# A change to a kernel

A Trainium2 kernel in raw Bass. Each change is traced through the code before it is run; then its result is given, and at the end why.

## The inputs

From the reference program:

~~~python
kernel_name = 'mk_dlrm_tower_d1_rec_r8_5430c8'
~~~

The reference program's inputs, by name, type and shape:

~~~text
dense_ctx: float32 [512, 16]
ids: int32 [512, 39]
tbl_0: float32 [1250, 16]
tbl_1: float32 [1250, 16]
tbl_2: float32 [1000, 16]
tbl_3: float32 [12500, 16]
tbl_4: float32 [125000, 16]
tbl_5: float32 [1250, 16]
tbl_6: float32 [1000, 16]
tbl_7: float32 [12500, 16]
tbl_8: float32 [12500, 16]
tbl_9: float32 [125000, 16]
tbl_10: float32 [125000, 16]
tbl_11: float32 [125000, 16]
tbl_12: float32 [12500, 16]
tbl_13: float32 [125000, 16]
tbl_14: float32 [1250, 16]
tbl_15: float32 [1250, 16]
tbl_16: float32 [1000, 16]
tbl_17: float32 [125000, 16]
tbl_18: float32 [1000, 16]
tbl_19: float32 [1250, 16]
tbl_20: float32 [12500, 16]
tbl_21: float32 [125000, 16]
tbl_22: float32 [1000, 16]
tbl_23: float32 [125000, 16]
tbl_24: float32 [1000, 16]
tbl_25: float32 [12500, 16]
tbl_26: float32 [1000, 16]
tbl_27: float32 [1000, 16]
tbl_28: float32 [12500, 16]
tbl_29: float32 [1250, 16]
tbl_30: float32 [1250, 16]
tbl_31: float32 [125000, 16]
tbl_32: float32 [1000, 16]
tbl_33: float32 [1000, 16]
tbl_34: float32 [1250, 16]
tbl_35: float32 [1250, 16]
tbl_36: float32 [1000, 16]
tbl_37: float32 [1250, 16]
tbl_38: float32 [1250, 16]
W_top1: float32 [400, 512]
b_top1: float32 [512]
W_top2: float32 [512, 256]
b_top2: float32 [256]
W_top3: float32 [256, 1]
L0_rec_W0: float32 [128, 1521]
L0_rec_b0: float32 [128]
L0_rec_W1: float32 [128, 4992]
L0_rec_b1: float32 [128]
L0_rec_W2: float32 [128, 4992]
L0_rec_b2: float32 [128]
~~~

## The kernel

This version passes the check below. Parts that the changes do not touch are left out, as marked.

~~~python
import concourse.bass as bass
from concourse import mybir
from contextlib import ExitStack
import numpy as np
F32 = mybir.dt.float32
F32R = mybir.dt.float32r
I32 = mybir.dt.int32
ALU = mybir.AluOpType
ACT = mybir.ActivationFunctionType
AX = mybir.AxisListType
VOCAB = [1250, 1250, 1000, 12500, 125000, 1250, 1000, 12500, 12500, 125000, 125000, 125000, 12500,
         125000, 1250, 1250, 1000, 125000, 1000, 1250, 12500, 125000, 1000, 125000, 1000, 12500, 1000,
         1000, 12500, 1250, 1250, 125000, 1000, 1000, 1250, 1250, 1000, 1250, 1250]
B, NF, D, H = 512, 39, 16, 128
CTX = 16
T1, T2 = 512, 256
P = 128
TB = P // D
TG = 4
GB = TB * TG
NG = B // GB
NJ = 40
PG = 2
# ... lines 24 to 38 stand in the diff
D_SLOTS, V_SLOTS, G_SLOTS = ([k for k in range(NBK) if KIND[k] == x] for x in "DVG")
assert len(V_SLOTS) == 3 and len(G_SLOTS) == 3 and LAST4 in G_SLOTS[0:2]
N_ACT = len(V_SLOTS) + len(G_SLOTS)
STEPS = [(5, 5), (6, 6), (7, 7), (9, 9), ('V', 9), ('G', 9), ('A', 9), ('F', 9), ('H', 9)]
DONE, n = {}, 0
for what, _ in STEPS:
# ... lines 45 to 96 stand in the diff
            return es.enter_context(nc.sbuf_tensor(name, shape, dt))
        def pb(name):
            return es.enter_context(nc.psum_tensor(name, [P, 512], F32))
        def sem(name):
# ... lines 101 to 114 stand in the diff
        sv = [scaled[:, i, :] for i in range(3)]
        sg = [scaled[:, 3 + i, :] for i in range(3)]
        gsum = [scaled[:, 6 + i, :] for i in range(2)]
        acc = sb("acc", [P, 512])
        acc_b = sb("acc_b", [P, 512])
        x2 = sb("x2", [P, 2, H])
        rows = [sb("rows", [P, QF, D]), sb("rows_second", [P, QF, D])]
# ... lines 122 to 128 stand in the diff
        first_sb = sb("first_sb", [P, QF], I32)
        idx = sb("idx", [P, 2, QF], I32)
        ident = sb("ident", [P, P])
        bmask = sb("bmask", [P, TB])
# ... lines 133 to 163 stand in the diff
        s_gadd = sem("s_gadd")
        s_chain = sem("s_chain")
        s_outer = sem("s_outer")
        s_outer_sb = sem("s_outer_sb")
        s_w2 = sem("s_w2")
# ... lines 169 to 175 left out
        s_h1ps = sem("s_h1ps")
        s_h1 = sem("s_h1")
        s_h2ps = sem("s_h2ps")
        s_h2 = sem("s_h2")
        s_yps = sem("s_yps")
# ... lines 181 to 238 stand in the diff
        @block.sync
        def _(sp):
            sp.dma_start(ids_sb[:, :], ids).then_inc(s_ids, 16)
            sp.dma_start(first_sb[:, :], first_row).then_inc(s_ids, 16)
            sp.dma_start(ident[:, :], ident_in).then_inc(s_const, 16)
            sp.dma_start(bmask[:, :], bmask_in).then_inc(s_const, 16)
            sp.dma_start(bias[:, 0:1], b0).then_inc(s_const, 16)
            sp.dma_start(bias[:, 1:2], b2).then_inc(s_const, 16)
            sp.dma_start(bias[:, 4:8], bt1).then_inc(s_const, 16)
            sp.dma_start(bias[:, 8:10], bt2).then_inc(s_const, 16)
            sp.dma_start(bias[:, 10:12], wt3).then_inc(s_const, 16)
            sp.dma_start(sg[G_SLOTS.index(LAST4)][:, 3 * H:4 * H], b1.broadcast_to((P, H))).then_inc(s_const, 16)
# ... lines 251 to 258 stand in the diff
            sp.dma_start(wt2_sb, wt2).then_inc(s_top, 16)
            sp.dma_start(ctx_sb[:, :], ctx_t).then_inc(s_top, 16)
            sp.wait_ge(s_ysb, 1)
            sp.dma_start(out, acc[0:1, 0:B]).then_inc(s_out, 16)
# ... lines 263 to 280 stand in the diff
                if k < 4:
                    for i in range(4):
# ... lines 283 to 292 stand in the diff
                        last = nc.tensor.transpose(
                            ps[:, t * 2 * HALF1:t * 2 * HALF1 + HALF1 + QF],
# ... lines 295 to 321 stand in the diff
                pe.wait_ge(s_chain, count(g, TG * CHAIN, (t + 1) * CHAIN))
                pe.wait_ge(s_embd, n + 1)
                if not (isinstance(n, int) and n == 0):
                    pe.wait_ge(s_outer_sb, n)
                nc.tensor.matmul(ps_g[:, 0:TB * NJ], x2[:, t % 2, :],
                                 embd[:, :, :].rearrange("p b j -> p (b j)"),
                                 start=True, stop=True).then_inc(s_outer, 1)
# ... lines 329 to 349 stand in the diff
                        pe.wait_ge(s_x1, count(g, 2, 1))
                    if not (first and s < YB):
                        tb, kb = divmod((s - YB) % NS, NBK)
                        gb = g if s >= YB else g - 1
                        if KIND[kb] == "D":
                            pe.wait_ge(s_chain, count(gb, TG * CHAIN, tb * CHAIN + DONE[kb]))
                        else:
                            n = sum(KIND[i] != "D" for i in range(kb + 1))
                            pe.wait_ge(s_scaled, count(gb, TG * N_ACT, tb * N_ACT + n))
                    f, m = fields_of(k)
                    o = y[s % YB][:, 0:m * H]
                    if first and t == 0:
                        pe.wait_ge(s_w1lo, k + 1)
                    hi = x1_hi[:, par, t * P:(t + 1) * P]
                    lo = x1_lo[:, par, t * P:(t + 1) * P]
                    nc.tensor.matmul(o, hi, w_hi[:, f * H:(f + m) * H], start=True, stop=False)
# ... lines 366 to 382 stand in the diff
                body(pair * 2 + 2, 0)
            body(NG - 1, 1, last=True)
            def h1_early(m):
                c = slice(m * P, (m + 1) * P)
                nc.tensor.matmul(h1_ps[m][:, :], wt1_sb[:, 0, c], x_sum0, start=True, stop=False)
# ... lines 388 to 399 stand in the diff
            for m in range(4):
                nc.tensor.matmul(h1_ps[m][:, :], wt1_sb[:, 1, m * P:(m + 1) * P], outer[:, NF, :],
                                 start=False, stop=False)
            def fields3(j, half, start=False, stop=False):
                pe.wait_ge(s_w2lo, j + 3)
# ... lines 405 to 421 left out
            for m in range(2):
                for c in range(4):
                    pe.wait_ge(s_h1, c + 1)
                    last = nc.tensor.matmul(h2_ps[m][:, :], wt2_sb[:, c, m * P:(m + 1) * P], scaled[:, c, :],
                                            start=(c == 0), stop=(c == 3))
                last.then_inc(s_h2ps, 1)
            for c in range(2):
                pe.wait_ge(s_h2, c + 1)
                last = nc.tensor.matmul(ps_g[0:1, :], bias[:, 10 + c:11 + c], scaled[:, 6 + c, :],
                                        start=(c == 0), stop=(c == 1))
# ... lines 432 to 461 stand in the diff
                if y_before is not None:
# ... lines 463 to 470 stand in the diff
                nc.scalar.copy(outer[:, :, bass.ds(n * TB, TB)],
                               ps_g[:, 0:TB * NJ].rearrange("p (b j) -> p j b", b=TB)).then_inc(s_outer_sb, 1)
# ... lines 473 to 492 stand in the diff
                        outer_out(g if t else g - 1, (t - 1) % TG)
# ... lines 494 to 500 stand in the diff
                    if KIND[k] == "V":
                        v = V_SLOTS.index(k)
                        dst = sv[v]
                        if not fresh:
                            after = DONE[D_SLOTS[0]] if v == 0 else DONE["V"]
                            act.wait_ge(s_chain, count(g, TG * CHAIN, (t - 1) * CHAIN + after))
                    else:
                        v = G_SLOTS.index(k)
                        dst = sg[v]
                        if not fresh:
                            act.wait_ge(s_gadd, count(g, TG * 2, (t - 1) * 2 + (1 if v < 2 else 2)))
                    for i in range(m):
                        last_i = nc.scalar.mul(dst[:, i * H:(i + 1) * H], y[s % YB][:, i * H:(i + 1) * H],
                                               embs[:, par, t, f + i:f + i + 1])
# ... lines 515 to 533 stand in the diff
                body(pair * 2 + 1, 1)
                body(pair * 2 + 2, 0)
            act.wait_ge(s_x1, 2 * NG)
            nc.scalar.activation(x_sum0, z0[:, :], ACT.Identity, bias=b0x, scale=1.0).then_inc(s_z, 1)
            body(NG - 1, 1, last=True)
            outer_out(NG - 1, TG - 1)
            def high3(j, half, free=None):
# ... lines 541 to 543 left out
                nc.scalar.copy(w2_hi_flat[:, c], w2_raw[:, bass.ds(j * H, 3 * H)]).then_inc(s_w2hi, 1)
                for i in range(3):
                    nc.scalar.copy(o_hi[3 * half + i],
                                   outer_flat[:, bass.ds((j + i) * B, B)]).then_inc(s_ohi, 1)
            act.wait_ge(s_w2, 16)
            act.wait_ge(s_l0, NCH * NG)
            act.wait_ge(s_outer_sb, NG * TG)
            act.wait_ge(s_y, NS * NG)
# ... lines 552 to 557 left out
            act.wait_ge(s_l2, NF)
            nc.scalar.activation(x_sum2, ps_x1[:, :], ACT.Identity, bias=b2x, scale=1.0).then_inc(s_z, 1)
            for m in range(4):
                act.wait_ge(s_h1ps, m + 1)
                nc.scalar.activation(scaled[:, m, :], h1_ps[m][:, :], ACT.Relu, bias=bias[:, 4 + m:5 + m],
                                     scale=1.0).then_inc(s_h1, 1)
            for m in range(2):
                act.wait_ge(s_h2ps, m + 1)
                nc.scalar.activation(scaled[:, 6 + m, :], h2_ps[m][:, :], ACT.Relu, bias=bias[:, 8 + m:9 + m],
# ... lines 567 to 589 stand in the diff
                                               in1=x1_hi[:, par, :].bitcast(F32), op0=ALU.add,
                                               op1=ALU.subtract).then_inc(s_x1, 1)
                nc.vector.reduce_sum(z0[:, bass.ds(g1 * GB, GB)],
                                     ps_x1[:, :].rearrange("p (b d) -> p b d", d=D),
                                     axis=AX.X).then_inc(s_x1, 1)
            def body(g, par, first=False, last=False):
                for s in range(NS):
                    t, k = divmod(s, NBK)
                    base = t * CHAIN
                    def chained(n):
# ... lines 600 to 612 stand in the diff
                            bank = y[(t * NBK + step) % YB]
                            dve.wait_ge(s_y, count(g, NS, t * NBK + step + 1))
                            start = step == D_SLOTS[0]
                            if start:
                                a = sum(KIND[i] != "D" for i in range(V_SLOTS[0] + 1))
                                dve.wait_ge(s_scaled, count(g, TG * N_ACT, t * N_ACT + a))
                            for i in range(m):
# ... lines 620 to 624 left out
                                nc.vector.scalar_tensor_tensor(
                                    out=acc[:, b], in0=bank[:, b], scalar=embs[:, par, t, f + i:f + i + 1],
                                    in1=sv[0][:, b] if start else acc[:, b],
                                    op0=ALU.mult, op1=ALU.add).then_inc(s_chain, 1)
                        elif step == "V":
                            a = sum(KIND[i] != "D" for i in range(V_SLOTS[2] + 1))
                            dve.wait_ge(s_scaled, count(g, TG * N_ACT, t * N_ACT + a))
                            chained(0)
                            nc.vector.tensor_tensor(acc_b[:, :], sv[1], sv[2], ALU.add).then_inc(s_chain, 1)
                        elif step == "G":
                            dve.wait_ge(s_gadd, count(g, TG * 2, t * 2 + 2))
                            chained(DONE["V"])
                            nc.vector.tensor_tensor(acc_b[:, :], acc_b[:, :], gsum[1],
                                                    ALU.add).then_inc(s_chain, 1)
                        elif step == "A":
                            chained(DONE["G"])
                            nc.vector.tensor_tensor(acc[:, :], acc[:, :], acc_b[:, :],
                                                    ALU.add).then_inc(s_chain, 1)
                        elif step == "F":
                            chained(DONE["A"])
                            nc.vector.tensor_tensor(acc_b[:, 0:256], acc[:, 0:256], acc[:, 256:512],
                                                    ALU.add).then_inc(s_chain, 1)
                        else:
                            chained(DONE["F"])
                            tile_before = count(g, TG, t - 1)
                            if not (isinstance(tile_before, int) and tile_before <= 0):
# ... lines 651 to 661 stand in the diff
                nc.vector.tensor_tensor(w_lo[:, c], w1_raw[:, c], w_hi[:, c].bitcast(F32),
# ... lines 663 to 685 stand in the diff
                body(pair * 2 + 2, 0)
            body(NG - 1, 1, last=True)
            def low3(j, half):
                for i in range(3):
                    dve.wait_ge(s_ohi, j + (i + 1))
                    nc.vector.tensor_tensor(o_lo[3 * half + i], outer_flat[:, bass.ds((j + i) * B, B)],
                                            o_hi[3 * half + i].bitcast(F32), ALU.subtract).then_inc(s_olo, 1)
# ... lines 693 to 697 left out
        def _(pool):
            def row_numbers(at, buffer):
                pool.sem_inc(s_pool_passed)
                nc.gpsimd.tensor_tensor(idx[:, buffer, :], ids_sb[:, bass.ds(at, QF)], first_sb[:, :],
                                        ALU.add).then_inc(s_idx, 2)
            def gather(buffer, i):
# ... lines 704 to 706 left out
                ).then_inc(s_rows[buffer], 16)
            def block_diagonal(g, par, t):
# ... lines 709 to 711 left out
                nc.gpsimd.tensor_tensor(embd[:, :, :],
                                        embs[:, par, t, :].unsqueeze(1).broadcast_to((P, TB, NJ)),
                                        bmask[:, :].unsqueeze(2).broadcast_to((P, TB, NJ)),
                                        ALU.mult).then_inc(s_embd, 1)
            def add(g, t, which, first):
                slot = G_SLOTS[which + 1]
                a = sum(KIND[i] != "D" for i in range(slot + 1))
                pool.wait_ge(s_scaled, count(g, TG * N_ACT, t * N_ACT + a))
                if which == 0:
                    if not (first and t == 0):
                        pool.wait_ge(s_gadd, count(g, TG * 2, t * 2))
                    nc.gpsimd.tensor_tensor(gsum[0], sg[0], sg[1], ALU.add).then_inc(s_gadd, 1)
                else:
                    pool.wait_ge(s_gadd, count(g, TG * 2, t * 2 + 1))
                    if not (first and t == 0):
# ... lines 727 to 733 stand in the diff
                        block_diagonal(g, par, i)
                    elif what == "add":
                        add(g, i // 2, i % 2, first)
                    elif last:
                        continue
# ... lines 739 to 763 stand in the diff
                body(pair * 2 + 1, 1)
                body(pair * 2 + 2, 0)
            body(NG - 1, 1, last=True)
            pool.wait_ge(s_rows[0], 16 * QF * (NIDX // PG - 1) - 16 * (QF - N_EVEN))
            def weights3(j, half, threes):
                c = slice(3 * half * H, 3 * (half + 1) * H)
                pool.wait_ge(s_w2hi, threes)
                pool.sem_inc(s_pool_passed)
                nc.gpsimd.tensor_tensor(w2_lo_flat[:, c], w2_raw[:, bass.ds(j * H, 3 * H)],
                                        w2_hi_flat[:, c].bitcast(F32), ALU.subtract).then_inc(s_w2lo, 3)
# ... lines 774 to 777 left out
def _layout(inputs):
# ... lines 779 to 782 left out
    ids = ids.reshape(NIDX // PG, GB2, 2, QF).transpose(2, 1, 0, 3).reshape(P, NIDX // PG * QF)
    first = np.zeros(NJ, np.int32)
    first[0:NF] = np.cumsum([0] + VOCAB[:-1])
    first_row = np.repeat(first.reshape(2, 1, QF), GB2, axis=1).reshape(P, QF)
# ... lines 787 to 802 stand in the diff
        return w.reshape(H, NF, H).transpose(2, 1, 0).reshape(H, NF * H)
    return [
        ("table", table), ("ids_g", ids), ("first_row", first_row), ("ident_c", ident), ("bmask_c", bmask),
        ("w0a", chunks(w0a, NCH).reshape(P, NCH * H)), ("w0b", chunks(w0b, NCH).reshape(P, NCH * H)),
# ... lines 807 to 814 left out
def kernel(**inputs):
    import concourse.bacc as bacc
    from concourse.bass_utils import run_bass_kernel_spmd
    nc = bacc.Bacc("TRN2", target_bir_lowering=False, num_devices=1)
    arrays, args = {}, []
    for name, a in _layout(inputs):
        a = np.ascontiguousarray(a)
# ... lines 822 to 827 stand in the diff
~~~

## The check

Each version is built for the chip and then run in the instruction-level simulator with its race detector on. The run must end, and the outputs must be finite and agree with the reference within bounds. A version can fail by a data race, a semaphore race, a deadlock, NaN or inf, wrong values, a read of memory that it has not written, or a refusal by the build. The simulator fills memory that was never written with NaN and refuses most reads of bytes that still belong to an earlier tile. The race detector takes semaphore waits and drains, with what follows from them, as order. Queue order serves between TensorE's matmuls and transposes, except in the row-tile case below; on another engine it does not order a compute instruction's write after an earlier compute instruction's read, whatever the distance. It also counts as data races, when nothing orders them, two engines on one PSUM bank and 32-partition quadrant, reads included; two matmuls from different row tiles of one tiling mode into one bank and quadrant; and two Pool instructions in which different Q7 cores both read or both write the same 16 partitions, the cores being counted from each operand's start partition. A wait on an engine's compute instruction covers its earlier compute instructions. Most reads of SBUF or PSUM bytes last written under another tensor's name are refused, padding included.

## Change 1, to the kernel above

~~~diff
--- before.py
+++ after.py
@@ -24,15 +24,15 @@
 GB2 = PG * GB
 QF = NJ // 2
 HALF1 = 32
+NSH = 3
 NCH = 7
-FBLOCKS = [(0, 7), (7, 7), (14, 7), (21, 6), (27, 6), (33, 6)]
-BLOCK_PAIRS = [m * (NF - a) for a, m in FBLOCKS]
-BLOCK_ENDS = [sum(BLOCK_PAIRS[:i + 1]) for i in range(len(FBLOCKS))]
-NPAIR = BLOCK_ENDS[-1]
-assert (NCH - 1) * P < NPAIR <= NCH * P
+PP = NF * NSH
+XROWS = 2 * NF - 20
+XBASE = [17 - NSH * c for c in range(NCH - 1)] + [0]
+SHIFTS = [[19 - base - r for r in range(NSH)] for base in XBASE]
 NBK = 10
 NS = TG * NBK
-YB = 4
+YB = 5
 KIND = "GGVVGDDDVD"
 FIELDS4 = [2, 9, 3, 1, 0, 4, 5, 6, 7, 8]
 LAST4 = FIELDS4.index(9)
@@ -45,52 +45,32 @@
     n += 4 if what in D_SLOTS else 1
     DONE[what] = n
 CHAIN = n
-T_AT = {0: 4, 1: 8, 2: 10, 3: 17, 4: 20, 5: 28, 6: 28}
-M_AT = {0: 8, 1: 15, 2: 18, 3: 22, 4: 27, 5: 33, 6: 33}
-E_AT = {0: 0, 1: 2, 2: 5, 3: 9, 4: 16}
-PE_AT = {(what, i): slot for what, at in (("T", T_AT), ("E", E_AT), ("M", M_AT)) for i, slot in at.items()}
-COPY_AT = 5
-E4_ODD = 0
+E_AT = {4: 7, 0: 10, 1: 12, 2: 15, 3: 18}
+M_AT = {0: 9, 1: 13, 2: 16, 3: 20, 4: 24, 5: 28, 6: 32}
 ACT_LEAD = 1
-DVE_LAG = 1
-X1_ACT, X1_DVE = 33, 35
-N_EVEN = 10
-POOL_BOTH = {("diagonal", t): t * NBK + [8.1, 8.1, 8.1, 8.1][t] for t in range(TG)}
-POOL_BOTH |= {("add", 2 * t + w): t * NBK + [5.5, 7.5][w] for t in range(TG) for w in range(2)}
-GATHER_EVEN = [11, 12, 12, 13, 16, 20, 20, 26, 33, 35]
-GATHER_ODD = [2, 5, 5, 6, 8, 21, 21, 23, 23, 24]
-PAIRS_EVEN, PAIRS_ODD = [22.9, 26, 30, 30], [10, 15, 28, 36.9]
-POOL_AT = [POOL_BOTH | {("gather", i): GATHER_EVEN[i] for i in range(N_EVEN)}
-           | {("pairs", t): PAIRS_EVEN[t] for t in range(TG)},
-           POOL_BOTH | {("gather", N_EVEN + i): GATHER_ODD[i] for i in range(QF - N_EVEN)}
-           | {("pairs", t): PAIRS_ODD[t] for t in range(TG)}]
-def extras(shift=0, kinds="TEM"):
-    at = {}
-    for (what, i), s in sorted(PE_AT.items(), key=lambda x: x[1]):
-        if what in kinds:
-            at.setdefault(max(0, s + shift), []).append((what, i))
-    return at
-def with_extras(shift, kinds):
-    even = extras(shift, kinds)
-    odd = {s: [e for e in es if e[0] != "E"] for s, es in even.items()}
-    if "E" in kinds:
-        odd.setdefault(max(0, E4_ODD + shift), []).insert(0, ("E", 4))
-    return [even, odd]
-PE_EXTRA, ACT_EXTRA, DVE_EXTRA = with_extras(0, "TEM"), with_extras(-ACT_LEAD, "TE"), with_extras(DVE_LAG, "T")
+X1_ACT, X1_DVE = 34, 36
 G_SLOT = 7
 G_ACT = 7
-UNITS = [[e for s in range(NS) for e in extra.get(s, []) if e[0] in "TE"] for extra in PE_EXTRA]
-NU = [len(units) for units in UNITS]
-assert NU[0] % 2 == 0 and NU[1] % 2 == 0
-PRO = [("E", k, 0) for k in range(5)] + [("T", 0, 0), ("T", 1, 0), ("E", 4, 1)]
-PRO += [("T", c, 0) for c in range(2, NCH)]
-PRO_UNITS = [(what, i) for what, i, _ in PRO]
-NPU = len(PRO_UNITS)
+POOL_BOTH = {("diagonal", t): t * NBK + 8.1 for t in range(TG)}
+POOL_BOTH |= {("add", 2 * t + w): t * NBK + [5.5, 7.5][w] for t in range(TG) for w in range(2)}
+POOL_BOTH |= {("product", c): M_AT[c] - 5.1 for c in range(NCH)}
+N_EVEN = 10
+GATHER_EVEN = [19, 20, 22, 23, 26, 30, 31, 34, 37, 39]
+GATHER_ODD = [0, 2, 3, 5, 9, 13, 16, 20, 22, 26]
+POOL_AT = [POOL_BOTH | {("gather", i): GATHER_EVEN[i] for i in range(N_EVEN)},
+           POOL_BOTH | {("gather", N_EVEN + i): GATHER_ODD[i] for i in range(QF - N_EVEN)}]
+EVEN_E = [4, 0, 1, 2, 3]
+ODD_E = [4]
 NIDX = NG + 2 * PG
+def units(par):
+    return EVEN_E if par == 0 else ODD_E
+def pe_extra(s, par):
+    es = [("E", i) for i in units(par) if E_AT[i] == s]
+    return es + [("M", c) for c in range(NCH) if M_AT[c] == s]
 def count(g, per_group, within):
     return g * per_group + within
 def build(nc, table, ids, first_row, ident_in, bmask_in, w0a, w0b, w1, w2, b0, b1, b2,
-          wt1, wt1c, bt1, wt2, bt2, wt3, ctx_t, out):
+          wt1, wt1c, bt1, wt2, bt2, wt3, ctx_t, xt, out):
     es = ExitStack()
     with es:
         def sb(name, shape, dt=F32):
@@ -101,14 +81,12 @@
             return es.enter_context(nc.semaphore(name))
         w_hi = sb("w_hi", [P, NF * H], F32R)
         w_lo = sb("w_lo", [P, NF * H], F32R)
-        w0_hi = sb("w0_hi", [P, NCH, H], F32R)
-        w0_lo = sb("w0_lo", [P, NCH, H], F32R)
+        w0s = sb("w0s", [P, NCH, H])
         outer = sb("outer", [P, NJ, B])
         outer_flat = outer[:, :, :].rearrange("p j b -> p (j b)")
-        pairs = sb("pairs", [P, 2, TG, NPAIR])
-        pairs_flat = pairs[:, :, :, :].rearrange("p a t n -> p (a t n)")
-        pt_hi = sb("pt_hi", [P, 2, 512], F32R)
-        pt_lo = sb("pt_lo", [P, 2, 512], F32R)
+        xa = sb("xa", [P, 2, 512])
+        xb = sb("xb", [P, 2, NCH, 512])
+        xb_flat = xb[:, :, :, :].rearrange("p a c n -> p (a c n)")
         x1_hi = sb("x1_hi", [P, 2, 512], F32R)
         x1_lo = sb("x1_lo", [P, 2, 512], F32R)
         scaled = sb("scaled", [P, 8, 512])
@@ -122,7 +100,6 @@
         emb_t = sb("emb_t", [P, GB2, D])
         emb_t_flat = emb_t[:, :, :].rearrange("p b d -> p (b d)")
         ctx_sb = sb("ctx_sb", [CTX, B])
-        emb = sb("emb", [P, 2, TG, NJ])
         embs = sb("embs", [P, 2, TG, NJ])
         embd = sb("embd", [P, TB, NJ])
         ids_sb = sb("ids_sb", [P, NIDX // PG * QF], I32)
@@ -133,31 +110,28 @@
         z0 = sb("z0", [P, B])
         bias = sb("bias", [P, 16])
         y = [pb(f"y{i}") for i in range(YB)]
-        scr = [pb(f"scr{i}") for i in range(2)]
+        scr = pb("scr")
         ps_x1 = pb("ps_x1")
         ps_g = pb("ps_g")
         s_ids = sem("s_ids")
         s_const = sem("s_const")
         s_w0 = sem("s_w0")
         s_w1 = sem("s_w1")
-        s_w0sum = sem("s_w0sum")
-        s_w0hi = sem("s_w0hi")
-        s_w0lo = sem("s_w0lo")
         s_w1hi = sem("s_w1hi")
         s_w1lo = sem("s_w1lo")
-        s_ones = sem("s_ones")
         s_idx = sem("s_idx")
         s_rows = [sem("s_rows"), sem("s_rows_second")]
         s_zero = sem("s_zero")
         s_unit = sem("s_unit")
         s_unit_act = sem("s_unit_act")
-        s_lo = sem("s_lo")
-        s_pairs = sem("s_pairs")
-        s_block = sem("s_block")
+        s_w0sum = sem("s_w0sum")
+        s_xt = sem("s_xt")
+        s_ab = [[sem(f"s_ab{par}_{c}") for c in range(NCH)] for par in range(2)]
+        s_prod = sem("s_prod")
+        s_prod_first = sem("s_prod_first")
         s_l0 = sem("s_l0")
         s_x1hi = sem("s_x1hi")
         s_x1 = sem("s_x1")
-        s_embs = sem("s_embs")
         s_embd = sem("s_embd")
         s_y = sem("s_y")
         s_scaled = sem("s_scaled")
@@ -181,58 +155,37 @@
         s_ysb = sem("s_ysb")
         s_out = sem("s_out")
         s_pe_passed = sem("s_pe_passed")
+        s_sp_passed = sem("s_sp_passed")
         s_pool_passed = sem("s_pool_passed")
-        w2_raw = pairs_flat[:, 0:NF * H]
-        wt1_sb = pairs_flat[:, NF * H:NF * H + 3 * T1].rearrange("p (c n) -> p c n", c=3)
-        wt1c_sb = pairs_flat[0:CTX, NF * H + 3 * T1:NF * H + 4 * T1]
+        w2_raw = xb_flat[:, 0:NF * H]
+        wt1_sb = xb_flat[:, NF * H:NF * H + 3 * T1].rearrange("p (c n) -> p c n", c=3)
+        wt1c_sb = xb_flat[0:CTX, NF * H + 3 * T1:NF * H + 4 * T1]
         wt2_sb = emb_t_flat[:, 0:4 * T2].rearrange("p (c n) -> p c n", c=4)
         w1_raw = outer_flat[:, 0:NF * H]
         w0a_raw = outer_flat[:, NF * H:NF * H + NCH * H]
         w0b_raw = outer_flat[:, NF * H + NCH * H:NF * H + 2 * NCH * H]
-        w0s = outer_flat[:, NF * H + 2 * NCH * H:NF * H + 3 * NCH * H]
-        w0_hi_f = w0_hi[:, :, :].rearrange("p c h -> p (c h)")
-        w0_lo_f = w0_lo[:, :, :].rearrange("p c h -> p (c h)")
+        w0s_f = w0s[:, :, :].rearrange("p c h -> p (c h)")
         b0_c, b2_c, b0x, b2x = (bias[:, i:i + 1] for i in range(4))
-        N_PAIRS_ALL = NG * TG
-        def chunk_rows(c):
-            return min(P, NPAIR - c * P)
-        def blocks_of(c):
-            return 1 + sum(end < c * P + chunk_rows(c) for end in BLOCK_ENDS)
         def fields_of(k):
             return FIELDS4[k] * 4, min(4, NF - FIELDS4[k] * 4)
         def columns_of(k):
             f, m = fields_of(k)
             return slice(f * H, (f + m) * H)
         def unit_number(g, par, u):
-            return u if g is None else count(g, sum(NU) // 2, NPU + par * (NU[0] - sum(NU) // 2) + u)
+            return u if g is None else count(g, 3, 5 + 2 * par + u)
         def unit_bank(g, u):
-            return y[u % YB] if g is None else scr[u % 2]
-        def chunk_number(g, c):
-            return c if g is None else count(g, NCH, NCH + c)
-        def seq(g, par):
-            return PRO_UNITS if g is None else UNITS[par]
-        def prev_unit(g, par, u):
-            if g is None:
-                return (None, 0, u - YB) if u >= YB else None
-            if u >= 2:
-                return g, par, u - 2
-            if isinstance(g, int) and g == 0:
-                return None
-            return g - 1, 1 - par, NU[1 - par] - 2 + u
-        def pt_buffers(g, c):
-            if g is None:
-                return [(pt_hi[:, 0, :], pt_lo[:, 0, :]), (pt_hi[:, 1, :], pt_lo[:, 1, :]),
-                        (x1_hi[:, 1, :], x1_lo[:, 1, :])][c % 3]
-            return pt_hi[:, c % 2, :], pt_lo[:, c % 2, :]
-        def chunks_before(units, u):
-            return sum(e[0] == "T" for e in units[:u])
-        w2_hi, w2_lo = w0_hi, w0_lo
-        w2_hi_flat, w2_lo_flat = w0_hi_f, w0_lo_f
+            return y[u] if g is None else scr
+        def embs_ready(g, par):
+            return count(g, 3, 5 - 2 * par)
+        w2_hi = x1_hi[:, :, :].rearrange("p a n -> p (a n)")[:, 0:6 * H].rearrange("p (c h) -> p c h", c=6)
+        w2_lo = x1_lo[:, :, :].rearrange("p a n -> p (a n)")[:, 0:6 * H].rearrange("p (c h) -> p c h", c=6)
+        w2_hi_flat = x1_hi[:, :, :].rearrange("p a n -> p (a n)")
+        w2_lo_flat = x1_lo[:, :, :].rearrange("p a n -> p (a n)")
         o_hi = [w_hi[:, i * B:(i + 1) * B] for i in range(6)]
         o_lo = [w_lo[:, i * B:(i + 1) * B] for i in range(6)]
         x_sum0, x_sum2 = z0[:, :], scaled[:, 5, :]
-        h1_ps = [scr[0], scr[1], y[0], y[1]]
-        h2_ps = [y[2], y[3]]
+        h1_ps = [scr, y[0], y[1], y[2]]
+        h2_ps = [y[3], y[4]]
         def tiles_of(ps):
             return ps[:, 0:TG * 2 * HALF1].rearrange("p (t q f) -> p t q f", t=TG, q=2)[:, :, :, 0:QF]
         block = es.enter_context(nc.Block())
@@ -251,8 +204,48 @@
             sp.dma_start(w0a_raw, w0a).then_inc(s_w0, 16)
             sp.dma_start(w0b_raw, w0b).then_inc(s_w0, 16)
             sp.dma_start(w1_raw, w1).then_inc(s_w1, 16)
-            sp.wait_ge(s_pairs, N_PAIRS_ALL)
-            sp.wait_ge(s_unit, unit_number(NG - 1, 1, 0))
+            def spread():
+                q0 = emb_t[0:QF, :, :].rearrange("p b d -> p (b d)")
+                q1 = emb_t[HALF1:HALF1 + QF, :, :].rearrange("p b d -> p (b d)")
+                sp.dma_start(xt[19:39, :], q0).then_inc(s_xt, 16)
+                sp.dma_start(xt[39:59, :], q1).then_inc(s_xt, 16)
+                sp.dma_start(xt[0:16, :], q1[0:16, :]).then_inc(s_xt, 16)
+                sp.dma_start(xt[16:19, :], q1[16:19, :]).then_inc(s_xt, 16)
+            def fetch(par):
+                def rows_at(base, step):
+                    return bass.AP(xt.tensor, base * GB2 * D + par * 512,
+                                   [[GB2 * D, NF], [step * GB2 * D, NSH], [1, 512]])
+                sp.dma_start(xa[0:PP, par, :],
+                             rows_at(19, 0)).then_inc(s_ab[par][0], 16)
+                for c in range(NCH):
+                    sp.dma_start(xb[0:PP, par, c, :],
+                                 rows_at(XBASE[c], 1)).then_inc(s_ab[par][c], 16)
+            sp.wait_ge(s_unit_act, 4)
+            spread()
+            sp.wait_ge(s_xt, 64)
+            fetch(0)
+            fetch(1)
+            def even(g):
+                sp.wait_ge(s_unit_act, unit_number(g, 0, 5))
+                for c in range(NCH):
+                    sp.wait_ge(s_ab[1][c], count(g, 16, 32) if c == 0 else count(g, 8, 16))
+                sp.sem_inc(s_sp_passed)
+                spread()
+                sp.wait_ge(s_xt, count(g, 32, 128))
+                sp.wait_ge(s_l0, count(g, NCH, NCH))
+                sp.sem_inc(s_sp_passed)
+                fetch(0)
+            def odd(g):
+                sp.wait_ge(s_l0, count(g, NCH, NCH))
+                sp.sem_inc(s_sp_passed)
+                fetch(1)
+            even(0)
+            with sp.Fori(0, NG // 2 - 1) as pair:
+                odd(pair * 2 + 1)
+                even(pair * 2 + 2)
+            for c in range(NCH):
+                sp.wait_ge(s_ab[0][c], (NG // 2 + 1) * (32 if c == 0 else 16))
+            sp.wait_ge(s_l0, NCH * NG)
             sp.dma_start(w2_raw, w2).then_inc(s_w2, 16)
             sp.dma_start(wt1_sb, wt1).then_inc(s_top, 16)
             sp.dma_start(wt1c_sb, wt1c).then_inc(s_top, 16)
@@ -263,18 +256,9 @@
             sp.wait_ge(s_out, 16)
         @block.tensor
         def _(pe):
-            def free_unit(g, par, u):
-                before = prev_unit(g, par, u)
-                if before is None:
-                    return
-                bg, bpar, bu = before
-                units = seq(bg, bpar)
-                if units[bu][0] == "T":
-                    pe.wait_ge(s_lo, chunk_number(bg, chunks_before(units, bu)) + 1)
-                else:
-                    pe.wait_ge(s_unit_act, unit_number(bg, bpar, bu) + 1)
             def step_e(g, par, u, k, half, from_rows, rows_wait):
-                free_unit(g, par, u)
+                if g is not None:
+                    pe.wait_ge(s_unit_act, unit_number(g, par, u))
                 ps = unit_bank(g, u)
                 if k == 0:
                     pe.wait_ge(*rows_wait)
@@ -283,10 +267,9 @@
                         last = nc.tensor.transpose(ps[0:QF, i * P:(i + 1) * P], from_rows[:, :, 4 * k + i],
                                                    ident[:, :])
                 else:
-                    if half == 0:
-                        back = next(n for n in range(1, u + 1) if seq(g, par)[u - n] == ("E", 3))
-                        pe.wait_ge(s_unit_act, unit_number(g, par, u - back) + 1)
-                    if g is not None:
+                    if g is None:
+                        pe.wait_ge(s_unit_act, 4)
+                    else:
                         pe.sem_inc(s_pe_passed)
                     for t in range(TG):
                         b = half * GB + t * TB
@@ -295,27 +278,14 @@
                             emb_t[0:HALF1 + QF, b:b + TB, :].rearrange("p b d -> p (b d)"),
                             ident[0:HALF1 + QF, 0:HALF1 + QF])
                 last.then_inc(s_unit, 1)
-            def step_t(g, gpar, u, c, par, pairs_wait):
-                free_unit(g, gpar, u)
-                ps = unit_bank(g, u)
-                if g is None:
-                    pe.wait_ge(s_block, blocks_of(c))
-                elif c == 0:
-                    pe.wait_ge(s_pairs, pairs_wait)
-                n = chunk_rows(c)
-                for t in range(TG):
-                    last = nc.tensor.transpose(ps[0:n, t * P:(t + 1) * P], pairs[:, par, t, c * P:c * P + n],
-                                               ident[:, :])
-                last.then_inc(s_unit, 1)
-            def step_m(g, c, x1_free):
-                pe.wait_ge(s_lo, chunk_number(g, c) + 1)
+            def step_m(g1, par1, c, x1_free):
+                if isinstance(g1, int) and g1 == 0:
+                    pe.wait_ge(s_prod_first, c + 1)
+                else:
+                    pe.wait_ge(s_prod, count(g1, NCH, c + 1 - NCH))
                 if c == 0 and x1_free is not None:
                     pe.wait_ge(s_x1, x1_free)
-                n = chunk_rows(c)
-                hi, lo = pt_buffers(g, c)
-                nc.tensor.matmul(ps_x1[:, :], w0_hi[0:n, c, :], hi[0:n, :], start=(c == 0), stop=False)
-                nc.tensor.matmul(ps_x1[:, :], w0_lo[0:n, c, :], hi[0:n, :], start=False, stop=False)
-                nc.tensor.matmul(ps_x1[:, :], w0_hi[0:n, c, :], lo[0:n, :], start=False,
+                nc.tensor.matmul(ps_x1[:, :], w0s[0:PP, c, :], xb[0:PP, par1, c, :], start=(c == 0),
                                  stop=(c == NCH - 1)).then_inc(s_l0, 1)
             def outer_products(g, t):
                 n = count(g, TG, t)
@@ -329,21 +299,15 @@
             def body(g, par, first=False, last=False):
                 for s in range(NS):
                     t, k = divmod(s, NBK)
-                    extra = PE_EXTRA[par].get(s, [])
-                    if first and s <= YB:
-                        extra = [e for n in range(YB + 1) for e in PE_EXTRA[par].get(n, [])] if s == YB else []
-                    for what, i in extra:
-                        u = UNITS[par].index((what, i)) if what != "M" else None
+                    for what, i in pe_extra(s, par):
                         if last:
                             continue
-                        if what == "T":
-                            step_t(g, par, u, i, 1 - par, count(g, TG, TG))
-                        elif what == "E":
-                            step_e(g, par, u, i, par, rows[1 if first else 0],
+                        if what == "E":
+                            step_e(g, par, units(par).index(i), i, 1 - par, rows[1 if first else 0],
                                    (s_rows[1], 16 * QF) if first else
                                    (s_rows[0], count(g, 16 * QF // PG, 16 * QF)))
                         else:
-                            step_m(g, i, count(g, 2, 2))
+                            step_m(count(g, 1, 1), 1 - par, i, count(g, 2, 2))
                     if k == G_SLOT and (t or not first):
                         outer_products(g if t else g - 1, (t - 1) % TG)
                     if s == 0:
@@ -366,17 +330,11 @@
                     nc.tensor.matmul(o, hi, w_lo[:, f * H:(f + m) * H], start=False, stop=False)
                     nc.tensor.matmul(o, lo, w_hi[:, f * H:(f + m) * H], start=False, stop=True).then_inc(s_y, 1)
             pe.wait_ge(s_const, 8 * 16)
-            for u, (what, i, n) in enumerate(PRO):
-                if what == "E":
-                    step_e(None, 0, u, i, n, rows[0], (s_rows[0], 16 * QF))
-                else:
-                    if i == 0:
-                        pe.wait_ge(s_w0lo, 1)
-                    step_t(None, 0, u, i, 0, None)
-                    if i >= 2:
-                        step_m(None, i - 2, None)
-            step_m(None, NCH - 2, None)
-            step_m(None, NCH - 1, None)
+            for k in range(5):
+                step_e(None, 0, k, k, 0, rows[0], (s_rows[0], 16 * QF))
+            pe.wait_ge(s_w0sum, 1)
+            for c in range(NCH):
+                step_m(0, 0, c, None)
             body(0, 0, first=True)
             with pe.Fori(0, NG // 2 - 1) as pair:
                 body(pair * 2 + 1, 1)
@@ -388,12 +346,11 @@
                 nc.tensor.matmul(h1_ps[m][:, :], wt1c_sb[:, c], ctx_sb[:, :], start=False, stop=False)
             pe.wait_ge(s_top, 4 * 16)
             pe.wait_ge(s_z, 1)
-            pe.wait_ge(s_lo, NCH * NG)
             pe.wait_ge(s_unit_act, unit_number(NG - 1, 1, 0))
             h1_early(0)
-            h1_early(1)
             outer_products(NG - 1, TG - 1)
             pe.wait_ge(s_scaled, NG * TG * N_ACT)
+            h1_early(1)
             h1_early(2)
             h1_early(3)
             pe.wait_ge(s_outer_sb, NG * TG)
@@ -432,30 +389,26 @@
             last.then_inc(s_yps, 1)
         @block.scalar
         def _(act):
-            def unit(g, gpar, u, what, i, par):
+            def unit(g, gpar, u, i, par):
                 act.wait_ge(s_unit, unit_number(g, gpar, u) + 1)
                 ps = unit_bank(g, u)
-                if what == "T":
-                    n = chunk_number(g, i)
-                    if g is None:
-                        if i >= 3:
-                            act.wait_ge(s_l0, i - 2)
-                    else:
-                        act.wait_ge(s_l0, n - (1 if i >= 2 else i))
-                    r = chunk_rows(i)
-                    nc.scalar.copy(pt_buffers(g, i)[0][0:r, :], ps[0:r, :]).then_inc(s_unit_act, 1)
-                elif i < 4:
-                    if g is None and i == 0:
-                        act.wait_ge(s_zero, 1)
-                    for q in range(2):
+                if i < 4:
+                    if i == 0:
+                        if g is None:
+                            act.wait_ge(s_zero, 1)
+                        else:
+                            act.wait_ge(s_xt, count(g, 32, 64))
+                    for q, n in ((0, QF), (1, QF - 1)):
                         last = nc.scalar.copy(
-                            emb_t[q * HALF1:q * HALF1 + QF, :, 4 * i:4 * i + 4].rearrange("p b d -> p d b"),
-                            ps[0:QF, :].rearrange("p (d q b) -> p q d b", d=4, q=2)[:, q])
+                            emb_t[q * HALF1:q * HALF1 + n, :, 4 * i:4 * i + 4].rearrange("p b d -> p d b"),
+                            ps[0:n, :].rearrange("p (d q b) -> p q d b", d=4, q=2)[:, q])
                     last.then_inc(s_unit_act, 1)
                 else:
-                    if g is not None:
-                        act.wait_ge(s_embs, count(g, 1, 1))
-                    nc.scalar.copy(emb[:, par, :, :].rearrange("p t (q f) -> p t q f", q=2),
+                    if not (g is None or isinstance(g, int) and g == 0):
+                        act.wait_ge(s_embd, count(g, TG, 0))
+                        act.wait_ge(s_scaled, count(g, TG * N_ACT, 0))
+                        act.wait_ge(s_chain, count(g, TG * CHAIN, DONE["A"] - CHAIN))
+                    nc.scalar.copy(embs[:, par, :, :].rearrange("p t (q f) -> p t q f", q=2),
                                    tiles_of(ps)).then_inc(s_unit_act, 1)
             def x1_high(g, par, chunks, y_before):
                 act.wait_ge(s_l0, chunks)
@@ -463,8 +416,6 @@
                     act.wait_ge(s_y, y_before)
                 nc.scalar.activation(x1_hi[:, par, :], ps_x1[:, :], ACT.Identity, bias=b0_c,
                                      scale=1.0).then_inc(s_x1hi, 1)
-            def copy_embs(par):
-                nc.scalar.copy(embs[:, par, :, 0:NF], emb[:, par, :, 0:NF]).then_inc(s_embs, 1)
             def outer_out(g, t):
                 n = count(g, TG, t)
                 act.wait_ge(s_outer, n + 1)
@@ -473,20 +424,9 @@
             def body(g, par, first=False, last=False):
                 for s in range(NS):
                     t, k = divmod(s, NBK)
-                    extra = ACT_EXTRA[par].get(s, [])
-                    if first and s <= 1:
-                        extra = [e for n in range(2) for e in ACT_EXTRA[par].get(n, [])] if s else []
-                    if s == COPY_AT and not last:
-                        if first:
-                            act.wait_ge(s_unit_act, PRO.index(("E", 4, 1)) + 1)
-                        else:
-                            act.wait_ge(s_embd, count(g, TG, 0))
-                            act.wait_ge(s_scaled, count(g, TG * N_ACT, 0))
-                            act.wait_ge(s_chain, count(g, TG * CHAIN, DONE["A"] - CHAIN))
-                        copy_embs(1 - par)
-                    for what, i in extra:
-                        if not last:
-                            unit(g, par, UNITS[par].index((what, i)), what, i, par)
+                    for i in units(par):
+                        if E_AT[i] - ACT_LEAD == s and not last:
+                            unit(g, par, units(par).index(i), i, 1 - par)
                     if s == X1_ACT and not last:
                         x1_high(g, 1 - par, count(g, NCH, 2 * NCH), count(g, NS, 0) if not first else None)
                     if k == G_ACT and (t or not first):
@@ -494,7 +434,7 @@
                     if KIND[k] == "D":
                         continue
                     if s == 0:
-                        act.wait_ge(s_embs, count(g, 1, 1))
+                        act.wait_ge(s_unit_act, embs_ready(g, par))
                     act.wait_ge(s_y, count(g, NS, s + 1))
                     f, m = fields_of(k)
                     fresh = first and t == 0
@@ -515,19 +455,14 @@
                     last_i.then_inc(s_scaled, 1)
             act.wait_ge(s_const, 8 * 16)
             nc.scalar.mul(bias[:, 2:4], bias[:, 0:2], float(D))
-            act.wait_ge(s_w0sum, 1)
-            nc.scalar.copy(w0_hi_f, w0s).then_inc(s_w0hi, 1)
             def weights_high(n):
                 act.wait_ge(s_w1, 16)
                 c = columns_of(n)
                 nc.scalar.copy(w_hi[:, c], w1_raw[:, c]).then_inc(s_w1hi, 1)
             for n in range(NBK):
                 weights_high(n)
-            for u, (what, i, n) in enumerate(PRO):
-                unit(None, 0, u, what, i, n)
-                if (what, i, n) == ("E", 4, 0):
-                    act.wait_ge(s_unit_act, u + 1)
-                    copy_embs(0)
+            for k in range(5):
+                unit(None, 0, k, k, 0)
             x1_high(None, 0, NCH, None)
             body(0, 0, first=True)
             with act.Fori(0, NG // 2 - 1) as pair:
@@ -567,23 +502,10 @@
                                      scale=1.0).then_inc(s_h2, 1)
             act.wait_ge(s_yps, 1)
             nc.scalar.copy(acc[0:1, 0:B], ps_g[0:1, :]).then_inc(s_ysb, 1)
-        def tile_pairs(eng, par, t, blocks=range(len(FBLOCKS))):
-            for i in blocks:
-                (a, m), at = FBLOCKS[i], BLOCK_ENDS[i] - BLOCK_PAIRS[i]
-                n = NF - a
-                last = eng.tensor_tensor(
-                    pairs[:, par, t, at:at + m * n].rearrange("p (j k) -> p j k", j=m),
-                    emb[:, par, t, a:a + m].unsqueeze(2).broadcast_to((P, m, n)),
-                    emb[:, par, t, a:NF].unsqueeze(1).broadcast_to((P, m, n)), ALU.mult)
-            return last
+        def product(eng, par, c):
+            return eng.tensor_tensor(xb[0:PP, par, c, :], xb[0:PP, par, c, :], xa[0:PP, par, :], ALU.mult)
         @block.vector
         def _(dve):
-            def chunk_low(g, par, c, u):
-                dve.wait_ge(s_unit_act, unit_number(g, par, u) + 1)
-                r = chunk_rows(c)
-                hi, lo = pt_buffers(g, c)
-                nc.vector.tensor_tensor(lo[0:r, :], unit_bank(g, u)[0:r, :], hi[0:r, :].bitcast(F32),
-                                        ALU.subtract).then_inc(s_lo, 1)
             def x1_low(g1, par):
                 dve.wait_ge(s_x1hi, count(g1, 1, 1))
                 nc.vector.scalar_tensor_tensor(out=x1_lo[:, par, :], in0=ps_x1[:, :], scalar=b0_c,
@@ -600,13 +522,10 @@
                         v = count(g, TG * CHAIN, base + n)
                         if not (isinstance(v, int) and v <= 0):
                             dve.wait_ge(s_chain, v)
-                    for what, i in DVE_EXTRA[par].get(s, []):
-                        if not last:
-                            chunk_low(g, par, i, UNITS[par].index((what, i)))
                     if s == X1_DVE and not last:
                         x1_low(g + 1, 1 - par)
                     if s == 0:
-                        dve.wait_ge(s_embs, count(g, 1, 1))
+                        dve.wait_ge(s_unit_act, embs_ready(g, par))
                     for step in [w for w, at in STEPS if at == k]:
                         if step in D_SLOTS:
                             f, m = fields_of(step)
@@ -651,11 +570,10 @@
                                 dve.wait_ge(s_outer, tile_before)
                             nc.vector.tensor_tensor(x2[:, t % 2, :], acc_b[:, 0:H], acc_b[:, H:2 * H],
                                                     ALU.add).then_inc(s_chain, 1)
-            nc.vector.memset(emb_t[:, :, :], 0.0).then_inc(s_zero, 1)
+            nc.vector.memset(emb_t[0:HALF1, :, :], 0.0)
+            nc.vector.memset(emb_t[HALF1:2 * HALF1, :, :], 1.0).then_inc(s_zero, 1)
             dve.wait_ge(s_w0, 32)
-            nc.vector.tensor_tensor(w0s, w0a_raw, w0b_raw, ALU.add).then_inc(s_w0sum, 1)
-            dve.wait_ge(s_w0hi, 1)
-            nc.vector.tensor_tensor(w0_lo_f, w0s, w0_hi_f.bitcast(F32), ALU.subtract).then_inc(s_w0lo, 1)
+            nc.vector.tensor_tensor(w0s_f, w0a_raw, w0b_raw, ALU.add).then_inc(s_w0sum, 1)
             def weights_low(n):
                 dve.wait_ge(s_w1hi, n + 1)
                 c = columns_of(n)
@@ -663,23 +581,10 @@
                                         ALU.subtract).then_inc(s_w1lo, 1)
             for n in range(NBK):
                 weights_low(n)
-            dve.wait_ge(s_unit_act, PRO.index(("E", 4, 0)) + 1)
-            c = 0
-            for i in range(len(FBLOCKS)):
-                while c < NCH and blocks_of(c) < i:
-                    chunk_low(None, 0, c, PRO.index(("T", c, 0)))
-                    c += 1
-                for t in range(TG):
-                    last = tile_pairs(nc.vector, 0, t, [i])
-                last.then_inc(s_block, 1)
-            for c in range(c, NCH - 1):
-                chunk_low(None, 0, c, PRO.index(("T", c, 0)))
-            dve.wait_ge(s_unit_act, PRO.index(("E", 4, 1)) + 1)
-            tile_pairs(nc.vector, 1, 0).then_inc(s_pairs, 1)
-            chunk_low(None, 0, NCH - 1, PRO.index(("T", NCH - 1, 0)))
+            for c in range(NCH):
+                dve.wait_ge(s_ab[0][c], 32 if c == 0 else 16)
+                product(nc.vector, 0, c).then_inc(s_prod_first, 1)
             x1_low(0, 0)
-            for t in range(1, TG):
-                tile_pairs(nc.vector, 1, t).then_inc(s_pairs, 1)
             body(0, 0, first=True)
             with dve.Fori(0, NG // 2 - 1) as pair:
                 body(pair * 2 + 1, 1)
@@ -727,7 +632,7 @@
                         pool.wait_ge(s_chain, count(g, TG * CHAIN, (t - 1) * CHAIN + DONE["G"]))
                     nc.gpsimd.tensor_tensor(gsum[1], gsum[0], sg[2], ALU.add).then_inc(s_gadd, 1)
             def body(g, par, first=False, last=False):
-                pool.wait_ge(s_embs, count(g, 1, 1))
+                pool.wait_ge(s_unit_act, embs_ready(g, par))
                 pool.sem_inc(s_pool_passed)
                 for (what, i), _ in sorted(POOL_AT[par].items(), key=lambda x: x[1]):
                     if what == "diagonal":
@@ -739,25 +644,22 @@
                     elif what == "gather":
                         if i == 0:
                             if not first:
-                                pool.wait_ge(s_unit, unit_number(g, par, UNITS[par].index(("E", 3))) + 1)
+                                pool.wait_ge(s_unit, unit_number(g, par, units(par).index(3)) + 1)
                             row_numbers(count(g, QF // PG, 2 * QF), 0)
                             pool.wait_ge(s_idx, count(g, 1, 6))
                             pool.sem_inc(s_pool_passed)
                         gather(0, i)
                     else:
-                        if i == 0:
-                            pool.wait_ge(s_unit_act, unit_number(g, par, UNITS[par].index(("E", 4))) + 1)
-                            pool.wait_ge(s_unit, NPU if first else
-                                         unit_number(g - 1, 1 - par, UNITS[1 - par].index(("T", NCH - 1))) + 1)
-                        tile_pairs(nc.gpsimd, par, i).then_inc(s_pairs, 1)
-            nc.gpsimd.memset(embs[:, :, :, NF:NJ], 1.0).then_inc(s_ones, 1)
+                        pool.wait_ge(s_ab[1 - par][i], count(g, 16, 32) if i == 0 and par == 0 else
+                                     count(g, 16, 48) if i == 0 else
+                                     count(g, 8, 16) if par == 0 else count(g, 8, 24))
+                        product(nc.gpsimd, 1 - par, i).then_inc(s_prod, 1)
             pool.wait_ge(s_ids, 32)
             for buffer in range(2):
                 row_numbers(buffer * QF, buffer)
                 pool.wait_ge(s_idx, 2 * (buffer + 1))
                 for i in range(QF):
                     gather(buffer, i)
-            pool.wait_ge(s_ones, 1)
             pool.wait_ge(s_const, 8 * 16)
             body(0, 0, first=True)
             with pool.Fori(0, NG // 2 - 1) as pair:
@@ -787,16 +689,21 @@
     ident = np.eye(P, dtype=np.float32)
     bmask = np.repeat(np.eye(TB, dtype=np.float32), D, axis=0)
     w0 = a["L0_rec_W0"].reshape(H, NF, NF)
-    w0a = np.zeros((NCH * P, H), w0.dtype)
-    w0b = np.zeros((NCH * P, H), w0.dtype)
-    at = 0
-    for f, m in FBLOCKS:
-        n = NF - f
-        w0a[at:at + m * n] = w0[:, f:f + m, f:].reshape(H, m * n).T
-        other = w0[:, f:, f:f + m].transpose(2, 1, 0).copy()
-        other[:, 0:m] = 0
-        w0b[at:at + m * n] = other.reshape(m * n, H)
-        at += m * n
+    w0a = np.zeros((NCH, P, H), w0.dtype)
+    w0b = np.zeros((NCH, P, H), w0.dtype)
+    done = set()
+    for c in range(NCH):
+        for r, shift in enumerate(SHIFTS[c]):
+            if shift in done:
+                continue
+            done.add(shift)
+            for j in range(NF):
+                k = (j - shift) % NF
+                w0a[c, NSH * j + r] = w0[:, j, k]
+                if shift:
+                    w0b[c, NSH * j + r] = w0[:, k, j]
+    assert done == set(range(NF // 2 + 1))
+    w0a, w0b = w0a.reshape(NCH * P, H), w0b.reshape(NCH * P, H)
     def chunks(x, n):
         return x.reshape(n, P, -1).transpose(1, 0, 2)
     def by_field(w):
@@ -822,6 +729,7 @@
         arrays[f"in_{name}"] = a
         args.append(nc.dram_tensor(f"in_{name}", a.shape, mybir.dt.from_np(a.dtype), kind="ExternalInput").ap())
     res = nc.dram_tensor("out_0", (1, B), F32, kind="ExternalOutput").ap()
-    build(nc, *args, res)
+    xt = nc.dram_tensor("xt", (XROWS + 1, GB2 * D), F32).ap()
+    build(nc, *args, xt, res)
     r = run_bass_kernel_spmd(nc, [arrays], core_ids=[0])
     return r.results[0]["out_0"].reshape(B, 1)
~~~

### Trace

1. Hunks in order.
 - Constants: NSH=3, PP=117, XROWS=58, XBASE, SHIFTS, YB=5, new slot tables, `units`, `pe_extra`; T units go.
 - Buffers: `pairs`, `pt_*`, `w0_hi/lo`, `emb` go; `w0s`, `xa`, `xb` come.
 - PSUM: five `y`, one `scr`, `ps_x1`, `ps_g`.
 - Semaphores: `s_xt`, `s_ab[2][7]`, `s_prod`, `s_prod_first`, `s_sp_passed` come; `s_w0hi`, `s_w0lo`, `s_lo`, `s_pairs`, `s_block`, `s_embs`, `s_ones` go.
 - Aliases: `w2_raw`, `wt1_sb` on `xb`; `w2_hi/lo` on `x1_hi/lo`; new `h1_ps`, `h2_ps`.
 - SP: `spread` to DRAM `xt`, `fetch` back.
 - PE, ACT, DVE, Pool: E units on `scr`, fp32 matmuls from `xb`, `product`, `embs` written directly.
 - Layout: shifted weights; `kernel` adds `xt`.

2. Space. Removed per partition: 28416 (`pairs`, NPAIR=888) + 8192 + 7168 + 1280 = 45056 B. Added: 3584 + 4096 + 28672 = 36352 B. The total shrinks. PSUM is 5+1+1+1 = 8 banks, exactly all. The `xb` alias needs 4992+1536+512 = 7040 of 7168 elements. `w2_hi` needs 768 of 1024.

3. Does `xt` hold what the weights assume? `xt[19:39]` gets fields 0..19, `xt[39:59]` fields 20..38 and the ones row, `xt[0:16]` fields 20..35, `xt[16:19]` fields 36..38. So row r is field (r-19) mod 39 for r ≤ 57. `rows_at(17, 1)` reaches 17+38+2 = 57; the tensor has 59 rows. Partition 3j+r holds field j-(19-base-r), which is `SHIFTS`. Bases 17,14,11,8,5,2,0 give shifts 2..0, 5..3, ..., 17..15, 19..17. The second 17 meets `if shift in done`, leaving zero weights. With 39 fields, shifts 1..19 meet each unordered pair once, and both orders are summed by `w0a`+`w0b`. The values agree.

4. Operand forms. `xa[0:PP, par, :]` is [117,512] against a source of [39,3,512]. Element counts match and the SBUF side steps partitions only in dim 0, which the Trainium skill's DMA page requires; a repeated source is allowed there. Whether the builder accepts unlike dimension counts is not shown. `product` has three SBUF operands starting at partition 0, legal for Pool and Vector. The matmul has K=117, N=512, both F32.

5. Are the ones and zeros written? `emb_t[0:HALF1]` gets 0.0 and `[32:64]` gets 1.0 with `s_zero`. ACT now writes 19 rows for q=1, so partition 51 stays 1.0. The transpose reads rows 0..51: all written. `tiles_of` puts row 51 in `embs` column 39, replacing the removed memset. ACT waits `s_zero`, whose inc on the second memset covers the first.

6. Unit numbers. Prologue 5, even body 5, odd body 1: starts are 5 (g=0), 10 (g=1), 11 (g=2); `3g+5+2par` gives 5, 10, 11. `embs_ready`: 5, 6, 11, the counts just after the matching E4. Final wait 45+7 = 52; total 5+8*5+7 = 52. Each `step_e` in the bodies waits for all earlier units, so one `scr` suffices and the odd E4 sees all of E0..E3.

7. Can ACT overwrite `emb_t` under the spread? E0 waits `s_xt` at 32g+64: 64 at g=0, 128 at g=2, each the full count of spreads issued. The next spread waits `s_unit_act` 3g+10, after E3. PE's E4 read precedes E0 through `s_unit`. Ordered both ways.

8. Can a spread overwrite `xt` under a fetch? For `fetch(1)`: g=0 waits 32 and 16; g=2 waits 64 and 32, after the prologue and `odd(1)`. For `fetch(0)`: its `s_ab[0]` feeds a product, then `s_l0`, then ACT's `x1_high` in the preceding body (the prologue at g=0), and the E units follow on ACT before the `s_unit_act` SP waits for. That chain closes it.

9. Can a fetch overwrite `xb` or `xa` in use? `even(0)` waits `s_l0` 7, group 0 consumed; `odd(1)` waits 14, group 1 consumed. The matmul follows the product via `s_prod_first` in group 0 and `s_prod` after it, so both `xa` reads and the in-place write are covered. Pool waits: g=0 on `s_ab[1]` 32/16; g=1 on `s_ab[0]` 64/32; g=2 on 64/32; g=3 on 96/48. Fetch counts so far are 1, 2, 2, 3. Each is the full sum issued, so the warning against intermediate DMA values is respected, and the next increment follows the wait through `s_l0`.

10. `s_prod` for g1=1 is 7+c+1-7 = c+1; for g1=2, c+8. Seven products per body match. The prologue uses `s_prod_first`, incremented by DVE. `w0s` is ready by `s_w0sum`.

11. `embs` reuse. E4 writes `embs[1-par]` after `s_embd` 4g, `s_scaled` 4g*N_ACT and `s_chain` through A of the last tile. These cover Pool, ACT's own reads and DVE. At g=0 parity 1 is fresh.

12. YB=5. NS=40 divides by 5, and both `y[s % YB]` and `bank` use it. Prologue units sit in `y[0..4]`; body 0's first five matmuls carry no bank wait. At s=0 PE waits `s_x1`, from DVE after ACT's `x1_high`, after ACT read all five. Closed by that wait.

13. Is there a cycle? ACT takes E4 at s=6; PE issues it at slot 7, needing banks of slots up to 1. E0: PE slot 9 needs slot 4, done before ACT s=9. E1: slot 11 needs 6, DVE's. E2: 14 needs 9. E3: 17 needs 12. Pool's product at 10.9 follows the diagonal at 8.1, which needs no more than PE's outer product at slot 7; M2 is at 16. Product 4 at 18.9 follows diagonal 18.1, PE slot 17; M4 is at 24. Product 6 at 26.9 precedes M6 at 32, and `X1_ACT` is 34. SP's `even(g)` needs E3 of body g, whose rows are gathered earlier. No cycle appears.

14. `ps_x1` and `x1` reuse: M0 waits `s_x1` 2g+2, both DVE reads of the prior group. `x1_high` waits `s_y` 40g.

15. Tail. `s_ab[0]` at 9*32 = 288 or 144: prologue plus eight even fetches. `fetch(1)` runs eight times, all consumed by `s_l0` 112. `w2`, `wt1` then land in idle `xb`; `wt2` in `emb_t` follows `s_xt` 576 = 64+8*64. `w2_hi` overwrites `x1_hi` after `act.wait_ge(s_y, NS * NG)`; Pool's `w2_lo` follows `s_w2hi`. `h1_early(0)` uses `scr` after count 52. `h1_early(1)` moved to `y[0]`, whose last user is a D slot on DVE; `outer_products(NG-1, 3)` waits the full `s_chain` first, and `s_scaled` covers ACT. Lines 405-421 and 541-557 are partly unseen.

16. Weighing. No printed line yields a race, a bad count or a wrong value. The riskiest access is the spread rewriting `xt` while a fetch may read it, closed by `sp.wait_ge(s_ab[1][c], ...)` and, for parity 0, the `s_l0` chain through ACT. The residual doubt is the builder's view of the [39,3,512] source. The forecast is a pass.

Verdict before the run: it passes the check (chance of passing: 80 in 100).

### Result

The version passed the check. It also gave the right result on a Trainium2 chip.

## Why change 1 passed

A near version failed with a semaphore race:

~~~text
SemaphoreRace: Pool (I-4025) increments semaphore 128:s_prod from 7 to 8 and is not ordered after PE (I-225)'s wait for it >= 1, which can be met by DVE (I-2585) (incremented it to 1) and also by this update: on hardware the wait may pass after either.
~~~

From that version to this one:

~~~diff
--- before.py
+++ after.py
@@ -129,4 +129,5 @@
         s_ab = [[sem(f"s_ab{par}_{c}") for c in range(NCH)] for par in range(2)]
         s_prod = sem("s_prod")
+        s_prod_first = sem("s_prod_first")
         s_l0 = sem("s_l0")
         s_x1hi = sem("s_x1hi")
@@ -279,5 +280,8 @@
                 last.then_inc(s_unit, 1)
             def step_m(g1, par1, c, x1_free):
-                pe.wait_ge(s_prod, count(g1, NCH, c + 1))
+                if isinstance(g1, int) and g1 == 0:
+                    pe.wait_ge(s_prod_first, c + 1)
+                else:
+                    pe.wait_ge(s_prod, count(g1, NCH, c + 1 - NCH))
                 if c == 0 and x1_free is not None:
                     pe.wait_ge(s_x1, x1_free)
@@ -580,5 +584,5 @@
             for c in range(NCH):
                 dve.wait_ge(s_ab[0][c], 32 if c == 0 else 16)
-                product(nc.vector, 0, c).then_inc(s_prod, 1)
+                product(nc.vector, 0, c).then_inc(s_prod_first, 1)
             x1_low(0, 0)
             body(0, 0, first=True)
~~~

The easiest break is the handover of the product count from the prologue to the steady bodies. DVE makes the first group's seven products. Pool makes the later ones, and its first stands at 9 - 5.1 = 3.9, ahead of every other item in `body(0, 0)`. In that body Pool waits before it only for `s_unit_act` at 5 and `s_ab[1][0]` at 32; its printed waits before the body are on `s_ids`, `s_idx` and `s_const`. None of them follows from PE having passed its prologue waits on products, or from DVE's increments that those waits count.

In the near version both engines incremented `s_prod`, and PE waited for `count(g1, NCH, c + 1)`, which is 1 for the first product. The message names that pair: Pool raises `s_prod` from 7 to 8, unordered after PE's wait for >= 1, which DVE's increment can also meet.

Here `product(nc.vector, 0, c).then_inc(s_prod_first, 1)` leaves DVE alone on one semaphore, and Pool alone on `s_prod`. PE waits for `s_prod_first` at c + 1 in group 0. After that it waits for `count(g1, NCH, c + 1 - NCH)`: 1 to 7 for group 1, 8 to 14 for group 2. Each wait then has increments from one engine only. The deciding rule fits the message: a wait must not be one that another engine's increment can also meet when that increment is ordered neither after the wait nor after the increments that the wait counted.

The trace in hindsight. The forecast was right. Step 10 comes closest to the deciding point: it counts c+1 and c+8 and puts DVE on `s_prod_first`. It does not ask why two semaphores are needed, or whether Pool's first product is ordered after PE's prologue waits. Step 16 names the `xt` rewrite as the riskiest access, whose chain in step 8 does hold, so the risk that the near version shows was closed only by its counts. The run settles the doubt of steps 4 and 16 about the [39,3,512] source. Step 13 leans on the partly unprinted `block_diagonal`, and step 15 on partly unseen tail lines.

To carry over. When a prologue on one engine and a steady loop on another feed the same consumer, check that the second engine's first increment is ordered after the consumer's waits on the first engine's counts or after the increments that those waits count, or that each engine has its own semaphore with the wait values rebased.
